# A change to a kernel

A Trainium2 kernel in raw Bass. Each change is traced through the code before it is run; then its result is given, and at the end why.

## The inputs

From the reference program:

~~~python
kernel_name = 'mk_early_fusion_d2_tok_img768_r4_841083'
~~~

The reference program's inputs, by name, type and shape:

~~~text
x: float32 [64, 3, 64, 64]
txt: float32 [64, 32, 192]
L0_tok_conv_w: float32 [192, 3, 16, 16]
L0_tok_conv_b: float32 [192]
L0_tok_pos_table: float32 [1024, 192]
L0_attn_ln1_w: float32 [192]
L0_attn_ln1_b: float32 [192]
L0_attn_ln2_w: float32 [192]
L0_attn_ln2_b: float32 [192]
L0_attn_decay: float32 [192]
L0_attn_first: float32 [192]
L0_attn_Wk_a: float32 [192, 192]
L0_attn_Wv_a: float32 [192, 192]
L0_attn_Wr_a: float32 [192, 192]
L0_attn_Wo_a: float32 [192, 192]
L0_attn_Wk_f: float32 [768, 192]
L0_attn_Wv_f: float32 [192, 768]
L0_attn_Wr_f: float32 [192, 192]
L0_ffn_w_fc: float32 [768, 192]
L0_ffn_b_fc: float32 [768]
L0_ffn_w_proj: float32 [192, 768]
L0_ffn_b_proj: float32 [192]
L0_ffn_alpha_e: float32 [3]
L0_ffn_alpha_r: float32 [3]
L1_attn_w_in: float32 [576, 192]
L1_attn_w_out: float32 [192, 192]
L1_ffn_router_w: float32 [8, 192]
L1_ffn_w1: float32 [8, 512, 192]
L1_ffn_w2: float32 [8, 192, 512]
~~~

## The kernel

This version passes the check below. Parts that the changes do not touch are left out, as marked.

~~~python
from contextlib import ExitStack
import numpy as np
import concourse.bass as bass
from concourse import mybir
# ... lines 5 to 10 stand in the diff
RMAX = bass.bass_isa.ReduceOp.max
RADD = bass.bass_isa.ReduceOp.add
P = 128
B, T, C = 64, 48, 192
TP, TX = 16, 32
HC = C // 2
NG, GB = 8, 8
GT = GB * T
NT = 3 * NG
KC = 768 // P
HID = 768
HCH = HID // P
ROWS = GB + GB // 2
TS = T + 1
EPS = 1e-5
NEG = -1e38
NH, DH = 12, 16
# ... lines 28 to 33 stand in the diff
NS = NP // 2
SETW = 2 * NH * T
BIAS_NAMES = ("conv_b",)
class Straight:
    def __init__(self, sem):
        self.sem, self.n = sem, 0
    def on(self, eng):
        self.eng = eng
        return self
    def did(self, ins):
        self.n += 1
        ins.then_inc(self.sem, 1)
    def settle(self):
        self.eng.wait_ge(self.sem, self.n)
class Steps:
    def __init__(self, eng, sem, per=0):
        self.eng, self.sem, self.per, self.base, self.n = eng, sem, per, 0, 0
    def turn(self, i):
        assert self.n in (0, self.per)
        self.base, self.n = i * self.per, 0
    def did(self, ins):
        self.n += 1
        ins.then_inc(self.sem, 1)
    def settle(self):
        self.eng.wait_ge(self.sem, self.base + self.n)
    def end(self):
        assert self.n == self.per, (self.n, self.per)
def bcast(ap, n, at):
    v = ap.unsqueeze(at)
# ... lines 63 to 75 stand in the diff
        H = sb("H", [P, NT, C])
        ident = sb("ident", [P, P])
        identb = sb("identb", [P, P], BF16)
        neghalf = sb("neghalf", [P, 16])
        stat = sb("stat", [P, 3, 6])
# ... lines 81 to 83 left out
        def norm(v, steps, src, dst, var_ready, rstd_ready, count, ready=None):
# ... lines 85 to 93 left out
            for j in range(3):
                ins = v.tensor_scalar(dst[:, j, :], src[:, j, :], mv[:, j, 0:1], rstd[:, j:j + 1],
                                      ALU.subtract, ALU.mult)
                if ready is None:
                    steps.did(ins)
                else:
                    ins.then_inc(ready, 1)
        def rsqrt(g, var_ready, rstd_ready, count):
# ... lines 102 to 108 stand in the diff
            MX = sb("MX", [P, 16], F32, att)
            wout = sb("wout", [HC, 2, C], BF16, att)
            Vi = sb("Vi", [P, NP, C], BF16, att)
            stage = ExitStack()
            with stage:
# ... lines 114 to 116 left out
                with real:
# ... lines 118 to 120 left out
                    ffn_and_project(nc, straight, passed, a, sem, sb, PS, H, ident, norm, rsqrt, Q, K, V, MX, SC, Qp, Kp)
                    quantise_qkv(nc, straight, passed, a, sem, sb, PS, SC, Q, K, V, Qp, Kp, Vi, wout, MX)
# ... lines 123 to 126 left out
                score_maximum(nc, straight, passed, sem, sb, PS, SC, Qp, Kp, Qs, Ks)
                softmax_rows(nc, straight, passed, sem, sb, PS, SC, Qp, Kp, Qs, Ks, E, RS)
                CTX = sb("CTX", [P, NP, C], F32, stage)
                context(nc, straight, passed, sem, sb, PS, SC, identb, E, RS, Vi, CTX)
                Y = E[:, 0:4, :].rearrange("p a n -> p (a n)").rearrange("p (j c) -> p j c", c=C)
                R = E[:, 4:8, :].rearrange("p a n -> p (a n)").rearrange("p (j c) -> p j c", c=C)
                project_out(nc, straight, passed, sem, sb, PS, SC, H, identb, norm, rsqrt, CTX, wout, Y, R)
# ... lines 134 to 144 stand in the diff
        def sb(name, shape, dt=F32):
            return sb_(name, shape, dt, scope)
        s = {n: sem("p2_" + n) for n in (
            "weights", "set_ready", "var", "rstd", "norm", "turned_f", "turned_g", "xf", "xg", "up", "gelu",
            "down", "h3", "qk", "qk_in", "v", "v_in", "f_dve", "g_dve", "m_dve", "wmaxes", "wmax_all",
            "zeros")}
        w0 = sb("w0", [HC, 2, HID])
        w1 = sb("w1", [P, HCH, C])
# ... lines 153 to 177 left out
        with nc.Block() as block:
            @block.sync
            def _(sp):
                def load(dst, src):
                    sp.dma_start(dst, src).then_inc(s["weights"], 16)
# ... lines 183 to 193 left out
            def _(gp):
                for x in (Qp, Kp):
                    gp.memset(x[:, :, :].rearrange("p c n -> p (c n)").bitcast(F32), 0.0).then_inc(s["zeros"], 1)
                gp.wait_ge(s["wmaxes"], 1)
                gp.partition_all_reduce(wmax[:, 1:2], wmax[:, 0:1], P, RMAX).then_inc(s["wmax_all"], 1)
                with gp.Fori(0, 2 * NG) as n:
                    rsqrt(gp, s["var"], s["rstd"], n + 1)
            @block.vector
            def _(v):
# ... lines 203 to 206 left out
                v.wait_ge(s["weights"], 16 * NW)
# ... lines 208 to 257 left out
                v.tensor_scalar(win[:, :, :], win[:, :, :], -MAGIC, None, ALU.add).then_inc(s["set_ready"], 1)
# ... lines 259 to 272 left out
                def norm_project(g, first=False):
                    proj.turn(g)
                    v.wait_ge(s["down"], g + 1)
# ... lines 276 to 285 left out
                def largest(g, behind):
                    maxima.turn(g)
                    v.wait_ge(s["norm"], (g + behind) * 6 + 6)
# ... lines 289 to 316 left out
            def _(pe):
                pe.wait_ge(s["set_ready"], 1)
                def turn(src, dst, turned):
                    for c in range(2):
                        for j in range(3):
                            mm = pe.transpose(dst[0:HC, c, j * P:(j + 1) * P], src[:, j, c * HC:(c + 1) * HC],
                                              ident[:, :])
                    mm.then_inc(turned, 1)
# ... lines 325 to 399 left out
def seen(eng, held):
    eng.sem_inc(held, 1)
(S_WIN, S_WOUT, S_Q, S_K, S_V, S_X, S_SCORE, S_ATT, S_CTX, S_Y, S_RN) = range(11)
class Scales:
    def __init__(self, v, steps, table):
        self.v, self.st, self.t = v, steps, table
    def col(self, k):
        return self.t[:, k:k + 1]
    def op(self, dst, src, s1, s2, op0, op1=None):
        if op1 is None:
            ins = self.v.tensor_scalar(self.col(dst), self.col(src), s1, None, op0)
        else:
            ins = self.v.tensor_scalar(self.col(dst), self.col(src), s1, s2, op0, op1)
# ... lines 413 to 417 left out
def quantise_qkv(nc, straight, passed, a, sem, sb_, PS, SC, Q, K, V, Qp, Kp, Vi, wout, MX):
    scope = ExitStack()
    with scope:
        def sb(name, shape, dt=F32):
            return sb_(name, shape, dt, scope)
# ... lines 423 to 442 left out
            def _(gp):
                gp.wait_ge(s["maxes"], 1)
                gp.partition_all_reduce(MX[:, 8:13], MX[:, 0:5], P, RMAX).then_inc(s["all"], 1)
# ... lines 446 to 490 left out
def score_maximum(nc, straight, passed, sem, sb_, PS, SC, Qp, Kp, Qs, Ks):
    scope = ExitStack()
# ... lines 493 to 498 left out
            def _(sp):
                for buf in range(2):
                    stage_qk(sp, Qp, Kp, Qs, Ks, buf, buf, s)
                with sp.Fori(1, NG // 2) as i:
                    for buf in range(2):
                        sp.wait_ge(s["used"], i * 2 + buf - 1)
                        stage_qk(sp, Qp, Kp, Qs, Ks, i * 2 + buf, buf, s)
# ... lines 506 to 520 left out
            def _(gp):
                gp.wait_ge(s["maxes"], 1)
                gp.partition_all_reduce(m[:, 3:4], m[:, 0:1], P, RMAX).then_inc(s["all"], 1)
# ... lines 524 to 528 left out
                loop = Steps(v, s["loop_dve"], 4)
# ... lines 530 to 552 left out
def softmax_rows(nc, straight, passed, sem, sb_, PS, SC, Qp, Kp, Qs, Ks, E, RS):
    scope = ExitStack()
    with scope:
        def sb(name, shape, dt=F32):
            return sb_(name, shape, dt, scope)
# ... lines 558 to 564 left out
            def _(sp):
                for buf in range(2):
                    stage_qk(sp, Qp, Kp, Qs, Ks, buf, buf, s)
                with sp.Fori(1, NG // 2) as i:
                    for buf in range(2):
                        sp.wait_ge(s["used"], i * 2 + buf - 1)
                        stage_qk(sp, Qp, Kp, Qs, Ks, i * 2 + buf, buf, s)
            @block.tensor
            def _(pe):
                with pe.Fori(0, NG // 2) as i:
                    for buf in range(2):
                        pe.wait_ge(s["staged%d" % buf], i * 32 + 32)
                        for half in range(2):
                            score_matmuls(pe, PS, Qs, Ks, buf, half).then_inc(s["scores"], 1)
                        pe.wait_ge(s["scores"], i * 4 + buf * 2 + 2)
                        pe.sem_inc(s["used"], 1)
                        pe.wait_ge(s["free"], i * 4 + buf * 2 + 2)
# ... lines 582 to 631 left out
def context(nc, straight, passed, sem, sb_, PS, SC, identb, E, RS, Vi, CTX):
    scope = ExitStack()
    with scope:
        def sb(name, shape, dt=F32):
            return sb_(name, shape, dt, scope)
# ... lines 637 to 643 left out
        with nc.Block() as block:
            @block.sync
            def _(sp):
                def stage(g):
                    for r0, r1, q0, w in ((0, PP, 0, 0), (0, T, 64, 1), (64, PP, 0, 1)):
                        sp.dma_start(Vs[r0:r1, w, :, :], Vi[q0:q0 + r1 - r0, bass.ds(g * 4, 4), :]
                                     ).then_inc(s["staged"], 16)
                stage(0)
                with sp.Fori(1, NG) as g:
                    sp.wait_ge(s["ctx"], g * 1)
                    stage(g)
# ... lines 655 to 665 left out
            def _(pe):
                with pe.Fori(0, NG) as g:
# ... lines 668 to 680 left out
                    for q in range(4):
                        pe.wait_ge(s["at"], g * 4 + q + 1)
                        seen(pe, passed)
                        for j in range(4):
                            for c in range(3):
                                for e in range(2):
                                    o, k, par = 64 * (j % 2), (j // 2) * 3 + c, j % 2
# ... lines 688 to 697 left out
            def _(act):
                with act.Fori(0, NG) as g:
                    for q in range(4):
                        act.wait_ge(s["turned"], g * 4 + q + 1)
# ... lines 702 to 704 left out
                    for par in range(2):
                        act.activation(CTX[0:PP, bass.ds(g * 4, 4), par * HC:(par + 1) * HC],
                                       PS[0:PP, 4 + par, 0:4 * HC].rearrange("p (q n) -> p q n", q=4),
                                       ACT.Identity).then_inc(s["ctx_in" if par else "free"], 1)
            @block.vector
            def _(v):
# ... lines 711 to 713 left out
                loop = Steps(v, s["loop_dve"], 1)
# ... lines 715 to 732 left out
                v.wait_ge(s["all"], 1)
# ... lines 734 to 740 left out
def project_out(nc, straight, passed, sem, sb_, PS, SC, H, identb, norm, rsqrt, CTX, wout, Y, R):
    scope = ExitStack()
    with scope:
        def sb(name, shape, dt=F32):
            return sb_(name, shape, dt, scope)
        s = {n: sem("p7_" + n) for n in ("loop_dve", "cf", "ci", "turned", "cT", "y", "y_in", "max", "var",
# ... lines 747 to 751 left out
        hn = sb("hn7", [P, 3, C])
        m = sb("m7", [P, 4])
        LOOP = 10
        with nc.Block() as block:
            @block.gpsimd
            def _(gp):
                with gp.Fori(0, NG) as g:
                    rsqrt(gp, s["var"], s["rstd"], g + 1)
                gp.wait_ge(s["maxes"], 1)
                gp.partition_all_reduce(m[:, 2:3], m[:, 0:1], P, RMAX).then_inc(s["all"], 1)
            @block.scalar
            def _(act):
                with act.Fori(0, NG) as g:
                    act.activation(cf[0:PP, :, :], CTX[0:PP, bass.ds(g * 4, 4), :], ACT.Identity,
                                   scale=SC[0:PP, 16:17], bias=SC[0:PP, 17:18]).then_inc(s["cf"], 1)
                    act.wait_ge(s["turned"], g + 1)
# ... lines 768 to 780 left out
            def _(pe):
                with pe.Fori(0, NG) as g:
# ... lines 783 to 789 left out
                    mm.then_inc(s["turned"], 1)
# ... lines 791 to 798 left out
            def _(v):
# ... lines 800 to 804 left out
                loop = Steps(v, s["loop_dve"], LOOP)
                with v.Fori(0, NG) as g:
                    loop.turn(g)
                    v.wait_ge(s["cf"], g + 1)
                    v.tensor_scalar(Ci[0:PP, :, :], cf[0:PP, :, :], -MAGIC, None, ALU.add).then_inc(s["ci"], 1)
# ... lines 810 to 812 left out
                    v.wait_ge(s["norm"], g * 3 + 3)
# ... lines 814 to 818 left out
                    v.tensor_reduce(m[:, 1:2],
                                    PS[:, 2:4, :].rearrange("p k (j c) -> p (k j) c", c=256)[:, 0:3, 0:C],
                                    AX.XY, ALU.max, apply_absolute_value=True).then_inc(s["max"], 1)
# ... lines 822 to 827 left out
                v.wait_ge(s["all"], 1)
# ... lines 829 to 834 left out
def batch_norm(nc, straight, passed, sem, sb_, PS, SC, H, Y, R):
    scope = ExitStack()
    with scope:
        def sb(name, shape, dt=F32):
            return sb_(name, shape, dt, scope)
        s = {n: sem("p8_" + n) for n in ("ones", "r", "mean", "centred", "square", "var", "vard", "pow",
                                         "maxes", "all", "pool")}
        ones = sb("ones8", [P, P])
        SQ = sb("SQ", [P, NT, C])
# ... lines 844 to 851 stand in the diff
                gp.memset(ones[:, :], 1.0 / (B * T)).then_inc(s["ones"], 1)
                gp.memset(nhalf[:, :], -0.5).then_inc(s["pool"], 1)
                gp.wait_ge(s["pool"], 1)
                gp.wait_ge(s["vard"], 1)
                gp.tensor_tensor(out=vr[:, :], in0=vr[:, :], in1=nhalf[:, :], op=ALU.pow).then_inc(s["pow"], 1)
                gp.wait_ge(s["maxes"], 1)
                gp.partition_all_reduce(m[:, 1:2], m[:, 0:1], P, RMAX).then_inc(s["all"], 1)
            @block.scalar
            def _(act):
                for k in range(NQ):
                    act.wait_ge(s["centred"], k + 1)
                    act.activation(SQ[:, k * QT:(k + 1) * QT, :], R[:, k * QT:(k + 1) * QT, :], ACT.Square
                                   ).then_inc(s["square"], 1)
            @block.tensor
            def _(pe):
                pe.wait_ge(s["ones"], 1)
                for n, (src, ready, done) in enumerate(((R, "r", "mean"), (SQ, "square", "var"))):
                    for k in range(NT):
                        if k % QT == 0:
                            pe.wait_ge(s[ready], k // QT + 1)
                        mm = pe.matmul(PS[:, n, 0:C], ones[:, :], src[:, k, :], start=k == 0, stop=k == NT - 1)
                    mm.then_inc(s[done], 1)
            @block.vector
            def _(v):
# ... lines 876 to 885 left out
                v.wait_ge(s["r"], NQ)
# ... lines 887 to 892 left out
                v.wait_ge(s["centred"], NQ)
# ... lines 894 to 898 left out
                v.wait_ge(s["all"], 1)
                st.did(v.tensor_scalar(SC[:, S_RN:S_RN + 1], m[:, 1:2], 1e-8, 1.0 / QMAX, ALU.max, ALU.mult))
                st.settle()
                sc.inverse(16, S_RN)
                st.did(v.tensor_scalar(R[:, :, :], R[:, :, :], SC[:, 16:17], MAGIC, ALU.mult, ALU.add))
                st.settle()
                st.did(v.tensor_scalar(R[:, :, :], R[:, :, :], -MAGIC, SC[:, S_RN:S_RN + 1], ALU.add, ALU.mult))
# ... lines 906 to 918 stand in the diff
        hn = sb("hn9", [P, 3, C])
# ... lines 920 to 951 stand in the diff
                        for j in range(3):
                            mm = pe.transpose(PS[0:HC, c, j * P:(j + 1) * P], hn[:, j, c * HC:(c + 1) * HC],
                                              ident[:, :])
                    mm.then_inc(s["turned"], 1)
                    pe.wait_ge(s["xs"], g * 2 + 2)
                    for j in range(3):
                        for c in range(2):
# ... lines 959 to 964 stand in the diff
                    act.wait_ge(s["turned"], g + 1)
                    for c in range(2):
# ... lines 967 to 975 stand in the diff
                    loop.did(v.tensor_scalar(hx[:, :, :], H[:, bass.ds(g * 3, 3), :], 1.0, None, ALU.mult))
                    loop.settle()
                    norm(v, loop, hx, hn, s["var"], s["rstd"], g + 1, s["norm"])
                    v.wait_ge(s["logits"], g + 1)
# ... lines 980 to 982 left out
                    v.tensor_tensor(lg[:, :, :], z, bcast(t3[:, 0, :], NE, 2), ALU.subtract
                                    ).then_inc(s["shifted"], 1)
                    v.wait_ge(s["exp"], g + 1)
                    loop.did(v.tensor_reduce(t3[:, 1, :], ex[:, :, :], AX.X, ALU.add))
                    loop.settle()
                    loop.did(v.reciprocal(t3[:, 2, :], t3[:, 1, :]))
                    loop.settle()
# ... lines 990 to 1001 stand in the diff
                for t in range(NT):
                    st.did(v.max(top[:, t, :], PR[:, t, :]))
                st.settle()
                for t in range(NT):
# ... lines 1006 to 1026 stand in the diff
                st.did(v.reciprocal(den[:, :], den[:, :]))
# ... lines 1028 to 1125 stand in the diff
        def sb(name, shape, dt=F32):
            return sb_(name, shape, dt, scope)
        px = sb("px", [P, KC, P])
        tb = sb("tb", [P, 2, C])
# ... lines 1130 to 1142 left out
        x0 = sb("x0", [P, 3, C])
        hn = sb("hn", [P, 3, C])
        hT = sb("hT", [HC, 2, GT])
# ... lines 1146 to 1164 left out
        x1 = sb("x1", [P, 3, C])
# ... lines 1166 to 1169 left out
        def rows(ps):
            return ps.rearrange("p k (r t) -> p (k r) t", t=64)
        def flat(ap):
            return ap.rearrange("p r t -> p (r t)")
# ... lines 1174 to 1183 left out
        with nc.Block() as block:
            @block.sync
            def _(sp):
                def load(dst, src):
                    sp.dma_start(dst, src).then_inc(s["weights"], 16)
# ... lines 1189 to 1208 left out
            def _(gp):
# ... lines 1210 to 1224 left out
                def front(g):
# ... lines 1226 to 1232 left out
                    gp.tensor_tensor(out=flat(E2[:, :, :]), in0=flat(KK[:, :, :]),
                                     in1=M[:, 1:1 + 2 * ROWS * TS], op=ALU.subtract).then_inc(s["d2"], 1)
# ... lines 1235 to 1253 left out
            def _(pe):
                pe.wait_ge(s["weights"], 16 * NW)
                pe.wait_ge(s["consts"], 1)
                def turn(src, ready, turned):
                    pe.wait_ge(*ready)
                    for c in range(2):
                        for j in range(3):
                            mm = pe.transpose(psT[0:HC, c, j * P:(j + 1) * P],
                                              src[:, j, c * HC:(c + 1) * HC], ident[:, :])
                    mm.then_inc(turned, 1)
# ... lines 1264 to 1281 left out
                def project(g):
                    pe.wait_ge(s["y"], g * 2 + 2)
                    for j, (Y, r0, nr) in enumerate(((YP, 0, 8), (YX, 0, 4), (YX, 4, 4))):
                        Y = Y[:, :, :]
                        up = Y[:, r0:r0 + nr, :].rearrange("p r t -> p (r t)")
# ... lines 1287 to 1333 left out
            def _(act):
                def load(dst, src):
                    act.dma_start(dst, src).then_inc(s["weights"], 16)
# ... lines 1337 to 1368 left out
                def turned(g):
# ... lines 1370 to 1379 left out
                def gates(g):
# ... lines 1381 to 1397 left out
            def _(v):
# ... lines 1399 to 1401 left out
                v.wait_ge(s["weights"], 16 * NW)
# ... lines 1403 to 1415 left out
                loop = Steps(v, s["loop_dve"], FRONT_DVE)
                back = Steps(v, s["back_dve"], BACK_DVE)
                def front(g):
# ... lines 1419 to 1432 left out
                    v.tensor_tensor(flat(E1[:, :, :]), flat(E1[:, :, :]), M[:, 1:1 + 2 * ROWS * TS],
                                    ALU.subtract).then_inc(s["e1"], 1)
# ... lines 1435 to 1474 left out
                def mixed(g):
# ... lines 1476 to 1480 left out
                    v.tensor_tensor(xh[:, :, :], x1[:, :, :], hc[:, :, :], ALU.add).then_inc(s["hc_free"], 1)
                def finish(g):
                    v.wait_ge(s["down"], g + 1)
# ... lines 1484 to 1499 left out
def _layouts(np_, i):
# ... lines 1501 to 1522 left out
    t["alpha_r"] = i["L0_ffn_alpha_r"].reshape(1, 3)
    t["b_fc"] = i["L0_ffn_b_fc"].reshape(HCH, P).T
    t["b_proj"] = i["L0_ffn_b_proj"].reshape(1, C)
    widths = np_.array([r * e for e in EMBEDS for r in RATIOS])
# ... lines 1527 to 1535 stand in the diff
def kernel(**inputs):
    import numpy as _np
    import concourse.bacc as _bacc
    from concourse import mybir as _mybir
    from concourse.bass_utils import run_bass_kernel_spmd as _run
    nc = _bacc.Bacc("TRN2", target_bir_lowering=False, num_devices=1)
    laid = _layouts(_np, {n: _np.asarray(v) for n, v in inputs.items()})
# ... lines 1543 to 1549 stand in the diff
    got[:, 0:TP] = o[:, 0].reshape(B, TP, C)
    got[:, TP:T] = o[:, 1:3].reshape(B, TX, C)
    return got
~~~

## The check

Each version is built for the chip and then run in the instruction-level simulator with its race detector on. The run must end, and the outputs must be finite and agree with the reference within bounds. A version can fail by a data race, a semaphore race, a deadlock, NaN or inf, wrong values, a read of memory that it has not written, or a refusal by the build. The simulator fills memory that was never written with NaN and refuses most reads of bytes that still belong to an earlier tile.

## Change 1, to the kernel above

~~~diff
--- before.py
+++ after.py
@@ -5,6 +5,7 @@
 F32 = mybir.dt.float32
 BF16 = mybir.dt.bfloat16
 U32 = mybir.dt.uint32
+I32 = mybir.dt.int32
 ALU = mybir.AluOpType
 ACT = mybir.ActivationFunctionType
 AX = mybir.AxisListType
@@ -28,6 +29,9 @@
 MAGIC = 12582912.0
 EMBEDS, RATIOS = (96, 144, 192), (2, 3, 4)
 NE, ID = 8, 512
+NQ = 4
+QT = NT // NQ
+NBLK = 2 * B * T // P + NE - 1
 QMAX = 127.0
 NP = B // 2
 PP = 112
@@ -63,13 +67,27 @@
     shape = list(v.shape)
     shape[at] = n
     return v.broadcast_to(shape)
-def program(nc, a, out):
+def program(nc, a, out, X_rows, Y_rows):
     ctx = ExitStack()
     with ctx:
         def sb(name, shape, dt=F32, scope=ctx):
             return scope.enter_context(nc.sbuf_tensor(name, shape, dt))
         def sem(name):
             return ctx.enter_context(nc.semaphore(name))
+        class EarlySems:
+            def __enter__(self):
+                self.scope, self.all = ExitStack(), []
+                return self
+            def __call__(self, name):
+                self.all.append(self.scope.enter_context(nc.semaphore(name)))
+                return self.all[-1]
+            def __exit__(self, *_):
+                with nc.Block() as block:
+                    @block.gpsimd
+                    def _(gp):
+                        for x in self.all:
+                            gp.sem_clear(x)
+                self.scope.close()
         PS = ctx.enter_context(nc.psum_tensor("PS", [P, 8, 512], F32))
         straight = Straight(sem("straight"))
         passed = sem("passed")
@@ -102,7 +120,8 @@
             g.wait_ge(var_ready, count)
             g.tensor_tensor(out=rstd[:, :], in0=varp[:, :], in1=neghalf[:, 0:3],
                             op=ALU.pow).then_inc(rstd_ready, 1)
-        embed_and_mix(nc, straight, passed, a, sem, sb, PS, H, ident, identb, neghalf, norm, rsqrt)
+        with EarlySems() as early:
+            embed_and_mix(nc, straight, passed, a, early, sb, PS, H, ident, identb, neghalf, norm, rsqrt)
         att = ExitStack()
         with att:
             SC = sb("SC", [P, 24], F32, att)
@@ -134,11 +153,14 @@
                 batch_norm(nc, straight, passed, sem, sb, PS, SC, H, Y, R)
         moe = ExitStack()
         with moe:
-            XT = sb("XT", [HC, 2, B * T], F32, moe)
-            G = sb("G", [P, NT, NE], F32, moe)
-            route(nc, straight, passed, a, sem, sb, PS, H, ident, norm, rsqrt, XT, G)
-            experts(nc, straight, passed, a, sem, sb, PS, H, XT, G)
-        nc_out(nc, sem, H, out)
+            GK = sb("GK", [P, 2, NT], F32, moe)
+            slots = sb("slots", [P, 2, NT], U32, moe)
+            owner = sb("owner", [P, NBLK], I32, moe)
+            W1 = sb("W1", [HC, NE * 2, ID], F32, moe)
+            W2 = sb("W2", [P, NE * 4, C], F32, moe)
+            route(nc, straight, passed, a, sem, sb, PS, H, ident, norm, rsqrt, W1, W2, GK, slots, owner, X_rows)
+            experts(nc, sem, sb, PS, ident, W1, W2, owner, X_rows, Y_rows)
+            combine(nc, passed, sem, sb, H, GK, slots, Y_rows, out)
 def ffn_and_project(nc, straight, passed, a, sem, sb_, PS, H, ident, norm, rsqrt, Q, K, V, MX, SC, Qp, Kp):
     scope = ExitStack()
     with scope:
@@ -844,8 +866,6 @@
         vr = sb("vr", [P, C])
         nhalf = sb("nhalf8", [P, C])
         m = sb("m8", [P, 2])
-        NQ = 4
-        QT = NT // NQ
         with nc.Block() as block:
             @block.gpsimd
             def _(gp):
@@ -906,13 +926,14 @@
                 st.settle()
                 st.did(v.tensor_tensor(H[:, :, :], H[:, :, :], R[:, :, :], ALU.add))
                 st.settle()
-def route(nc, straight, passed, a, sem, sb_, PS, H, ident, norm, rsqrt, XT, G):
+def route(nc, straight, passed, a, sem, sb_, PS, H, ident, norm, rsqrt, W1, W2, GK, slots, owner, X_rows):
     scope = ExitStack()
     with scope:
         def sb(name, shape, dt=F32):
             return sb_(name, shape, dt, scope)
         s = {n: sem("p9_" + n) for n in ("weights", "var", "rstd", "norm", "turned", "xs", "kept", "logits",
-                                         "shifted", "exp", "loop_dve", "part", "importance")}
+                                         "shifted", "exp", "loop_dve", "part", "importance", "experts",
+                                         "zero", "cleared", "chosen", "ranks", "slots", "sent")}
         rw = sb("rw", [HC, 2, NE])
         iota8 = sb("iota8", [P, NE])
         hx = sb("hx9", [P, 3, C])
@@ -920,32 +941,64 @@
         xs = sb("xs9", [HC, 2, GT])
         lg = sb("lg", [P, 3, NE])
         ex = sb("ex9", [P, 3, NE])
-        t3 = sb("t3", [P, 4, 3])
+        t3 = sb("t3", [P, 3, 3])
         PR = sb("PR", [P, NT, NE])
         top = sb("top", [P, NT, 8])
         idx = sb("idx", [P, NT, 8], U32)
         idf = sb("idf", [P, NT, 8])
         one = sb("one9", [P, 2, NT, NE])
         imp = sb("imp", [P, 2, NE])
+        G = sb("G", [P, NT, NE])
+        XN = sb("XN", [P, NT, C])
+        zero = sb("zero", [P, C])
+        tri = sb("tri", [P, P])
+        ones = sb("ones9", [P, P])
+        blocks = sb("blocks", [P, NBLK])
+        sel = sb("sel", [P, NT, NE])
+        tot = sb("tot", [P, NE, NT])
+        incl = sb("incl", [P, NE, NT])
+        off = sb("off", [P, NE, NT])
+        goon = sb("goon", [P, NE, NT])
+        nb = sb("nb", [P, 4, NE])
+        pick = sb("pick", [P, 2, NT, NE])
+        slf = sb("slf", [P, 2, NT])
+        own = sb("own", [P, NBLK, NE])
+        ownf = sb("ownf", [P, NBLK])
         den = sb("den9", [P, NT])
-        LOOP = 13
+        LOOP = 11
         with nc.Block() as block:
             @block.sync
             def _(sp):
                 sp.dma_start(rw[:, :, :], a["router"]).then_inc(s["weights"], 16)
                 sp.dma_start(iota8[:, :], a["iota8"].to_broadcast([P, NE])).then_inc(s["weights"], 16)
+                sp.dma_start(tri[:, :], a["tri"]).then_inc(s["weights"], 16)
+                sp.dma_start(blocks[:, :], a["blocks"].to_broadcast([P, NBLK])).then_inc(s["weights"], 16)
+                sp.wait_ge(s["zero"], 1)
+                sp.dma_start(X_rows.rearrange("(p b) c -> p b c", p=P), bcast(zero[:, :], NBLK, 1)
+                             ).then_inc(s["cleared"], 16)
+                sp.dma_start(W1[:, :, :], a["w1"]).then_inc(s["experts"], 16)
+                sp.dma_start(W2[:, :, :], a["w2"]).then_inc(s["experts"], 16)
+                sp.wait_ge(s["experts"], 32)
             @block.gpsimd
             def _(gp):
                 with gp.Fori(0, NG) as g:
                     rsqrt(gp, s["var"], s["rstd"], g + 1)
-                    gp.wait_ge(s["xs"], g * 2 + 2)
+                    gp.wait_ge(s["norm"], g * 3 + 3)
                     seen(gp, passed)
-                    gp.tensor_copy(XT[:, :, bass.ds(g * GT, GT)], xs[:, :, :]).then_inc(s["kept"], 1)
+                    gp.tensor_copy(XN[:, bass.ds(g * 3, 3), :], hn[:, :, :]).then_inc(s["kept"], 1)
                 gp.wait_ge(s["part"], 1)
                 gp.partition_all_reduce(imp[:, 1, :], imp[:, 0, :], P, RADD).then_inc(s["importance"], 1)
+                gp.wait_ge(s["slots"], 1)
+                gp.wait_ge(s["cleared"], 16)
+                gp.wait_ge(s["kept"], NG)
+                for t in range(NT):
+                    for k in range(2):
+                        gp.indirect_dma_start(X_rows, bass.IndirectOffsetOnAxis(slots[:, k, t:t + 1], 0),
+                                              XN[:, t, :], None).then_inc(s["sent"], 16)
+                gp.wait_ge(s["sent"], 16 * 2 * NT)
             @block.tensor
             def _(pe):
-                pe.wait_ge(s["weights"], 32)
+                pe.wait_ge(s["weights"], 64)
                 with pe.Fori(0, NG) as g:
                     pe.wait_ge(s["norm"], g * 3 + 3)
                     for c in range(2):
@@ -959,6 +1012,11 @@
                             mm = pe.matmul(PS[:, 2, j * NE:(j + 1) * NE], xs[:, c, j * P:(j + 1) * P], rw[:, c, :],
                                            start=c == 0, stop=c == 1)
                     mm.then_inc(s["logits"], 1)
+                pe.wait_ge(s["chosen"], 1)
+                for n, w in enumerate((tri, ones)):
+                    mm = pe.matmul(PS[:, 3 + n, 0:NT * NE], w[:, :], sel[:, :, :].rearrange("p t e -> p (t e)"),
+                                   start=True, stop=True)
+                mm.then_inc(s["ranks"], 1)
             @block.scalar
             def _(act):
                 with act.Fori(0, NG) as g:
@@ -967,9 +1025,13 @@
                         act.activation(xs[:, c, :], PS[0:HC, c, 0:GT], ACT.Identity).then_inc(s["xs"], 1)
                     act.wait_ge(s["shifted"], g + 1)
                     act.activation(ex[:, :, :], lg[:, :, :], ACT.Exp).then_inc(s["exp"], 1)
-                    act.wait_ge(s["kept"], g + 1)
             @block.vector
             def _(v):
+                st = straight.on(v)
+                v.memset(zero[:, :], 0.0).then_inc(s["zero"], 1)
+                st.did(v.memset(ones[:, :], 1.0))
+                st.did(v.memset(goon[:, :, 1:NT], 1.0))
+                st.did(v.memset(goon[:, :, 0:1], 0.0))
                 loop = Steps(v, s["loop_dve"], LOOP)
                 with v.Fori(0, NG) as g:
                     loop.turn(g)
@@ -990,12 +1052,9 @@
                     loop.did(v.tensor_tensor(PR[:, bass.ds(g * 3, 3), :], ex[:, :, :], bcast(t3[:, 2, :], NE, 2),
                                              ALU.mult))
                     loop.settle()
-                    v.wait_ge(s["norm"], g * 3 + 3)
-                    loop.did(v.memset(t3[:, 3, 0:1], 0.0))
-                    loop.did(v.memset(t3[:, 3, 1:2], 0.0))
+                    v.wait_ge(s["kept"], g + 1)
+                    seen(v, passed)
                     loop.end()
-                st = straight.on(v)
-                st.did(v.memset(idf[:, 0, 0:1], 0.0))
                 v.wait_ge(s["loop_dve"], LOOP * NG)
                 v.tensor_reduce(imp[:, 0, :], PR[:, :, :].rearrange("p t e -> p e t"), AX.X, ALU.add
                                 ).then_inc(s["part"], 1)
@@ -1006,21 +1065,65 @@
                     st.did(v.max_index(idx[:, t, :], top[:, t, :], PR[:, t, :]))
                 st.settle()
                 st.did(v.tensor_copy(idf[:, :, :], idx[:, :, :]))
-                v.wait_ge(s["importance"], 1)
-                st.did(v.tensor_scalar(imp[:, 0, :], imp[:, 1, :], -1.0, 1.0 - 0.9, ALU.add, ALU.mult))
-                st.settle()
-                st.did(v.tensor_scalar(imp[:, 0, :], imp[:, 0, :], 1.0, 0.01, ALU.add, ALU.add))
-                st.settle()
-                st.did(v.reciprocal(imp[:, 1, :], imp[:, 0, :]))
-                v.wait_ge(s["weights"], 32)
+                v.wait_ge(s["weights"], 64)
+                st.settle()
                 for k in range(2):
                     st.did(v.tensor_tensor(one[:, k, :, :], bcast(iota8[:, :], NT, 1),
                                            idf[:, :, k:k + 1].broadcast_to([P, NT, NE]), ALU.is_equal))
                 st.settle()
-                st.did(v.tensor_tensor(one[:, 0, :, :], one[:, 0, :, :], one[:, 1, :, :], ALU.add))
+                v.tensor_tensor(sel[:, :, :], one[:, 0, :, :], one[:, 1, :, :], ALU.add).then_inc(s["chosen"], 1)
+                v.wait_ge(s["ranks"], 1)
+                st.did(v.tensor_copy(tot[:, :, :], PS[:, 4, 0:NT * NE].rearrange("p (t e) -> p e t", e=NE)))
+                st.settle()
+                def flat(x):
+                    return x.rearrange("p e t -> p (e t)")
+                st.did(v.tensor_tensor_scan(flat(incl[:, :, :]), flat(goon[:, :, :]), flat(tot[:, :, :]), 0.0,
+                                            ALU.mult, ALU.add))
+                st.settle()
+                st.did(v.tensor_scalar(nb[:, 0, :], incl[:, :, NT - 1], 1.0 / P, (P - 1) / P - 0.5 + 0.5 / P,
+                                       ALU.mult, ALU.add))
+                st.did(v.tensor_tensor(off[:, :, :], incl[:, :, :], tot[:, :, :], ALU.subtract))
+                st.settle()
+                st.did(v.tensor_scalar(nb[:, 1, :], nb[:, 0, :], MAGIC, None, ALU.add))
+                st.settle()
+                st.did(v.tensor_scalar(nb[:, 0, :], nb[:, 1, :], -MAGIC, None, ALU.add))
+                st.settle()
+                st.did(v.tensor_tensor_scan(nb[:, 2, :], ones[:, 0:NE], nb[:, 0, :], 0.0, ALU.mult, ALU.add))
+                st.settle()
+                st.did(v.tensor_tensor(nb[:, 3, :], nb[:, 2, :], nb[:, 0, :], ALU.subtract))
+                st.settle()
+                st.did(v.scalar_tensor_tensor(off[:, :, :], bcast(nb[:, 3, :], NT, 2), float(P), off[:, :, :],
+                                              ALU.mult, ALU.add))
+                st.settle()
+                st.did(v.tensor_tensor(off[:, :, :], off[:, :, :],
+                                       PS[:, 3, 0:NT * NE].rearrange("p (t e) -> p e t", e=NE), ALU.add))
+                st.settle()
+                for k in range(2):
+                    st.did(v.tensor_tensor(pick[:, k, :, :], one[:, k, :, :],
+                                           off[:, :, :].rearrange("p e t -> p t e"), ALU.mult))
+                st.settle()
+                for k in range(2):
+                    st.did(v.tensor_reduce(slf[:, k, :], pick[:, k, :, :], AX.X, ALU.add))
+                st.settle()
+                v.tensor_copy(slots[:, :, :], slf[:, :, :]).then_inc(s["slots"], 1)
+                st.did(v.tensor_tensor(own[:, :, :], bcast(blocks[:, :], NE, 2), bcast(nb[:, 2, :], NBLK, 1),
+                                       ALU.is_ge))
+                st.settle()
+                st.did(v.tensor_reduce(ownf[:, :], own[:, :, :], AX.X, ALU.add))
+                st.settle()
+                st.did(v.tensor_scalar(ownf[:, :], ownf[:, :], float(NE - 1), None, ALU.min))
+                st.settle()
+                st.did(v.tensor_copy(owner[:, :], ownf[:, :]))
+                v.wait_ge(s["importance"], 1)
+                st.did(v.tensor_scalar(imp[:, 0, :], imp[:, 1, :], -1.0, 1.0 - 0.9, ALU.add, ALU.mult))
+                st.settle()
+                st.did(v.tensor_scalar(imp[:, 0, :], imp[:, 0, :], 1.0, 0.01, ALU.add, ALU.add))
+                st.settle()
+                st.did(v.reciprocal(imp[:, 1, :], imp[:, 0, :]))
+                st.settle()
                 st.did(v.tensor_tensor(PR[:, :, :], PR[:, :, :], bcast(imp[:, 1, :], NT, 1), ALU.mult))
                 st.settle()
-                st.did(v.tensor_tensor(PR[:, :, :], PR[:, :, :], one[:, 0, :, :], ALU.mult))
+                st.did(v.tensor_tensor(PR[:, :, :], PR[:, :, :], sel[:, :, :], ALU.mult))
                 st.settle()
                 st.did(v.tensor_reduce(den[:, :], PR[:, :, :], AX.X, ALU.add))
                 st.settle()
@@ -1028,98 +1131,164 @@
                 st.settle()
                 st.did(v.tensor_tensor(G[:, :, :], PR[:, :, :], bcast(den[:, :], NE, 2), ALU.mult))
                 st.settle()
-def experts(nc, straight, passed, a, sem, sb_, PS, H, XT, G):
+                for k in range(2):
+                    st.did(v.tensor_tensor(pick[:, k, :, :], one[:, k, :, :], G[:, :, :], ALU.mult))
+                st.settle()
+                for k in range(2):
+                    st.did(v.tensor_reduce(GK[:, k, :], pick[:, k, :, :], AX.X, ALU.add))
+                st.settle()
+def experts(nc, sem, sb_, PS, ident, W1, W2, owner, X_rows, Y_rows):
     scope = ExitStack()
     with scope:
         def sb(name, shape, dt=F32):
             return sb_(name, shape, dt, scope)
-        s = {n: sem("p10_" + n) for n in ("w0", "w1", "up", "silu", "down", "acc", "gates")}
-        w1s = sb("w1s", [HC, 2, 2, ID])
-        w2s = sb("w2s", [P, 2, 4, C])
-        hb = sb("hb", [P, 2, 4, 512])
-        Ge = sb("Ge", [P, 2, NT])
-        NB = B * T // 512
+        s = {n: sem("p10_" + n) for n in ("x0", "x1", "turned", "xT", "up", "silu", "h_turned", "hT", "down", "y",
+                                          "y_out0", "y_out1")}
+        xb = sb("xb", [P, 2, C])
+        xT = sb("xT10", [HC, 2, 2, P])
+        h = sb("h10", [P, 2, ID])
+        hT = sb("hT10", [P, 2, ID])
+        yb = sb("yb", [P, 2, C])
+        def steps(eng, step, first, last):
+            for b in range(first):
+                step(b, b % 2, b // 2)
+            with eng.Fori(first // 2, last // 2) as i:
+                for par in range(2):
+                    step(i * 2 + par, par, i)
+            for b in range(last, NBLK):
+                step(b, b % 2, b // 2)
+        def static(b):
+            return isinstance(b, int)
         with nc.Block() as block:
             @block.sync
             def _(sp):
-                def load(e, buf):
-                    sp.dma_start(w1s[:, buf, :, :], a["w1"][bass.ds(e, 1)].rearrange("e p c n -> p (e c) n")
-                                 ).then_inc(s["w%d" % buf], 16)
-                    sp.dma_start(w2s[:, buf, :, :], a["w2"][bass.ds(e, 1)].rearrange("e p c n -> p (e c) n")
-                                 ).then_inc(s["w%d" % buf], 16)
-                load(0, 0)
-                load(1, 1)
-                with sp.Fori(1, NE // 2) as i:
-                    for buf in range(2):
-                        sp.wait_ge(s["down"], (i * 2 + buf - 1) * NB)
-                        load(i * 2 + buf, buf)
+                def load(b, par, n):
+                    if not static(b) or b >= 2:
+                        sp.wait_ge(s["turned"], b - 1)
+                    sp.dma_start(xb[:, par, :], X_rows[bass.ds(b * P, P), :]).then_inc(s["x%d" % par], 16)
+                steps(sp, load, 2, NBLK - 1)
+            @block.gpsimd
+            def _(gp):
+                def store(b, par, n):
+                    gp.wait_ge(s["y"], b + 1)
+                    gp.dma_start(Y_rows[bass.ds(b * P, P), :], yb[:, par, :]).then_inc(s["y_out%d" % par], 16)
+                steps(gp, store, 2, NBLK - 1)
+                for par in range(2):
+                    gp.wait_ge(s["y_out%d" % par], 16 * ((NBLK + 1 - par) // 2))
             @block.tensor
             def _(pe):
-                with pe.Fori(0, NE // 2) as i:
-                    for buf in range(2):
-                        e = i * 2 + buf
-                        pe.wait_ge(s["w%d" % buf], i * 32 + 32)
-                        def up(b):
-                            for m in range(4):
-                                if b:
-                                    pe.wait_ge(s["silu"], (e * NB + b - 1) * 4 + m + 1)
-                                for c in range(2):
-                                    mm = pe.matmul(PS[:, m, :], w1s[:, buf, c, m * P:(m + 1) * P],
-                                                   XT[:, c, b * 512:(b + 1) * 512], start=c == 0, stop=c == 1)
-                                mm.then_inc(s["up"], 1)
-                        def down(b):
-                            pe.wait_ge(s["silu"], (e * NB + b + 1) * 4)
-                            if b >= 2:
-                                pe.wait_ge(s["acc"], e * NB + b - 1)
-                            for t in range(4):
-                                for m in range(4):
-                                    mm = pe.matmul(PS[:, 4 + 2 * (b % 2) + t // 2, (t % 2) * 256:(t % 2) * 256 + C],
-                                                   hb[:, b % 2, m, t * P:(t + 1) * P], w2s[:, buf, m, :],
-                                                   start=m == 0, stop=m == 3)
-                            mm.then_inc(s["down"], 1)
-                        up(0)
-                        for b in range(1, NB):
-                            up(b)
-                            down(b - 1)
-                        down(NB - 1)
-                        pe.wait_ge(s["acc"], (e + 1) * NB)
+                def turn(b, par, n):
+                    pe.wait_ge(s["x%d" % par], n * 16 + 16)
+                    for c in range(2):
+                        mm = pe.transpose(PS[0:HC, par, c * P:(c + 1) * P], xb[:, par, c * HC:(c + 1) * HC],
+                                          ident[:, :])
+                    mm.then_inc(s["turned"], 1)
+                def up(b, par, e):
+                    pe.wait_ge(s["xT"], b + 1)
+                    for c in range(2):
+                        mm = pe.matmul(PS[:, 2 + par, :], xT[:, par, c, :],
+                                       W1[:, bass.ds(e * 2 + c, 1), :].rearrange("p a n -> p (a n)"),
+                                       start=c == 0, stop=c == 1)
+                    mm.then_inc(s["up"], 1)
+                def turn_hidden(b, par):
+                    pe.wait_ge(s["silu"], b + 1)
+                    for m in range(4):
+                        mm = pe.transpose(PS[:, 4 + par, m * P:(m + 1) * P], h[:, par, m * P:(m + 1) * P],
+                                          ident[:, :])
+                    mm.then_inc(s["h_turned"], 1)
+                def down(b, par, e):
+                    pe.wait_ge(s["hT"], b + 1)
+                    if not static(b) or b >= 2:
+                        pe.wait_ge(s["y"], b - 1)
+                    for m in range(4):
+                        mm = pe.matmul(PS[:, 6 + par, 0:C], hT[:, par, m * P:(m + 1) * P],
+                                       W2[:, bass.ds(e * 4 + m, 1), :].rearrange("p a n -> p (a n)"),
+                                       start=m == 0, stop=m == 3)
+                    mm.then_inc(s["down"], 1)
+                def expert(b):
+                    return pe.value_load(owner[0:1, bass.ds(b, 1)], min_val=0, max_val=NE - 1)
+                def step(b, par, n):
+                    turn_hidden(b, par)
+                    if not static(b) or b + 1 < NBLK:
+                        up(b + 1, 1 - par, expert(b + 1))
+                    down(b, par, expert(b))
+                    if not static(b) or b + 2 < NBLK:
+                        turn(b + 2, par, n + 1)
+                turn(0, 0, 0)
+                turn(1, 1, 0)
+                up(0, 0, expert(0))
+                steps(pe, step, 2, NBLK - 3)
             @block.scalar
             def _(act):
-                with act.Fori(0, NE // 2) as i:
-                    for buf in range(2):
-                        e = i * 2 + buf
-                        for b in range(NB):
-                            for m in range(4):
-                                act.wait_ge(s["up"], (e * NB + b) * 4 + m + 1)
-                                if b >= 2 and m == 0:
-                                    act.wait_ge(s["down"], e * NB + b - 1)
-                                act.activation(hb[:, b % 2, m, :], PS[:, m, :], ACT.Silu).then_inc(s["silu"], 1)
-                        act.wait_ge(s["down"], (e + 1) * NB)
+                def taken(b, par, n):
+                    act.wait_ge(s["turned"], b + 1)
+                    if not static(b) or b >= 2:
+                        act.wait_ge(s["up"], b - 1)
+                    act.activation(xT[:, par, :, :], PS[0:HC, par, 0:2 * P].rearrange("p (c n) -> p c n", c=2),
+                                   ACT.Copy).then_inc(s["xT"], 1)
+                def silu(b, par, n):
+                    act.wait_ge(s["up"], b + 1)
+                    if not static(b) or b >= 2:
+                        act.wait_ge(s["h_turned"], b - 1)
+                    act.activation(h[:, par, :], PS[:, 2 + par, :], ACT.Silu).then_inc(s["silu"], 1)
+                def step(b, par, n):
+                    silu(b - 1, 1 - par, n)
+                    taken(b, par, n)
+                taken(0, 0, 0)
+                taken(1, 1, 0)
+                silu(0, 0, 0)
+                silu(1, 1, 0)
+                taken(2, 0, 1)
+                silu(2, 0, 1)
+                taken(3, 1, 1)
+                with act.Fori(2, (NBLK - 1) // 2) as i:
+                    for par in range(2):
+                        step(i * 2 + par, par, i)
+                step(NBLK - 1, 0, NBLK // 2)
+                silu(NBLK - 1, 0, NBLK // 2)
             @block.vector
             def _(v):
-                with v.Fori(0, NE // 2) as i:
-                    for buf in range(2):
-                        e = i * 2 + buf
-                        v.tensor_scalar(Ge[:, buf, :].unsqueeze(2), G[:, :, bass.ds(e, 1)], 1.0, None, ALU.mult
-                                        ).then_inc(s["gates"], 1)
-                        v.wait_ge(s["gates"], e + 1)
-                        for b in range(NB):
-                            v.wait_ge(s["down"], e * NB + b + 1)
-                            for t in range(4):
-                                k = b * 4 + t
-                                ins = v.scalar_tensor_tensor(
-                                    H[:, k, :], PS[:, 4 + 2 * (b % 2) + t // 2, (t % 2) * 256:(t % 2) * 256 + C],
-                                    Ge[:, buf, k:k + 1], H[:, k, :], ALU.mult, ALU.add)
-                            ins.then_inc(s["acc"], 1)
-                        v.wait_ge(s["acc"], (e + 1) * NB)
-def nc_out(nc, sem, H, out):
-    stored = sem("stored")
-    with nc.Block() as block:
-        @block.sync
-        def _(sp):
-            sp.dma_start(out[:, 0:NT // 2, :], H[:, 0:NT // 2, :]).then_inc(stored, 16)
-            sp.dma_start(out[:, NT // 2:, :], H[:, NT // 2:, :]).then_inc(stored, 16)
-            sp.wait_ge(stored, 32)
+                def step(b, par, n):
+                    v.wait_ge(s["h_turned"], b + 1)
+                    if not static(b) or b >= 2:
+                        v.wait_ge(s["down"], b - 1)
+                    v.tensor_copy(hT[:, par, :], PS[:, 4 + par, :]).then_inc(s["hT"], 1)
+                    v.wait_ge(s["down"], b + 1)
+                    if not static(b) or b >= 2:
+                        v.wait_ge(s["y_out%d" % par], n * 16)
+                    v.tensor_copy(yb[:, par, :], PS[:, 6 + par, 0:C]).then_inc(s["y"], 1)
+                steps(v, step, 2, NBLK - 1)
+def combine(nc, passed, sem, sb_, H, GK, slots, Y_rows, out):
+    scope = ExitStack()
+    with scope:
+        s = {n: sem("p11_" + n) for n in ["rows%d" % q for q in range(NQ)] + ["added", "stored"]}
+        yk = sb_("yk", [P, 2, NT, C], F32, scope)
+        with nc.Block() as block:
+            @block.gpsimd
+            def _(gp):
+                for q in range(NQ):
+                    for t in range(q * QT, (q + 1) * QT):
+                        for k in range(2):
+                            gp.indirect_dma_start(yk[:, k, t, :], None, Y_rows,
+                                                  bass.IndirectOffsetOnAxis(slots[:, k, t:t + 1], 0)
+                                                  ).then_inc(s["rows%d" % q], 16)
+            @block.vector
+            def _(v):
+                for q in range(NQ):
+                    v.wait_ge(s["rows%d" % q], 16 * 2 * QT)
+                    for k in range(2):
+                        for t in range(q * QT, (q + 1) * QT):
+                            ins = v.scalar_tensor_tensor(H[:, t, :], yk[:, k, t, :], GK[:, k, t:t + 1], H[:, t, :],
+                                                         ALU.mult, ALU.add)
+                        ins.then_inc(s["added"], 1)
+                        v.wait_ge(s["added"], 2 * q + k + 1)
+            @block.sync
+            def _(sp):
+                for q in range(NQ):
+                    sp.wait_ge(s["added"], 2 * q + 2)
+                    sp.dma_start(out[:, q * QT:(q + 1) * QT, :], H[:, q * QT:(q + 1) * QT, :]
+                                 ).then_inc(s["stored"], 16)
+                sp.wait_ge(s["stored"], 16 * NQ)
 def embed_and_mix(nc, straight, passed, a, sem, sb_, PS, H, ident, identb, neghalf, norm, rsqrt):
     scope = ExitStack()
     with scope:
@@ -1527,9 +1696,11 @@
     t["hmask"] = (np_.arange(HID).reshape(HCH, P).T[:, :, None] < widths).astype(np_.float32)
     t["cut"] = (np_.arange(P)[:, None] < EMBEDS[1] - HC).astype(np_.float32)
     t["iota8"] = np_.arange(NE, dtype=np_.float32).reshape(1, NE)
+    t["tri"] = np_.triu(np_.ones((P, P), np_.float32), 1)
+    t["blocks"] = np_.arange(NBLK, dtype=np_.float32).reshape(1, NBLK)
     t["router"] = fold(i["L1_ffn_router_w"])
-    t["w1"] = i["L1_ffn_w1"].transpose(0, 2, 1).reshape(NE, 2, HC, ID).transpose(0, 2, 1, 3)
-    t["w2"] = i["L1_ffn_w2"].transpose(0, 2, 1).reshape(NE, 4, P, C).transpose(0, 2, 1, 3)
+    t["w1"] = i["L1_ffn_w1"].transpose(0, 2, 1).reshape(NE * 2, HC, ID).transpose(1, 0, 2)
+    t["w2"] = i["L1_ffn_w2"].transpose(0, 2, 1).reshape(NE * 4, P, C).transpose(1, 0, 2)
     df = np_.stack([i["L0_attn_decay"], i["L0_attn_first"]])
     t["decfirst"] = np_.stack([df[:, 0:P], np_.concatenate([df[:, P:C], df[:, P:C]], 1)], 2).transpose(1, 0, 2)
     return {n: np_.ascontiguousarray(v) for n, v in t.items()}
@@ -1543,7 +1714,8 @@
     a = {n: nc.dram_tensor("in_" + n, v.shape, _mybir.dt.from_np(v.dtype), kind="ExternalInput").ap()
          for n, v in laid.items()}
     out = nc.dram_tensor("out_dram", (P, NT, C), F32, kind="ExternalOutput").ap()
-    program(nc, a, out)
+    rows = [nc.dram_tensor(n, (NBLK * P, C), F32, kind="Internal").ap() for n in ("x_rows", "y_rows")]
+    program(nc, a, out, *rows)
     r = _run(nc, [{"in_" + n: v for n, v in laid.items()}], core_ids=[0])
     o = r.results[0]["out_dram"].reshape(P, NG, 3, C).transpose(1, 2, 0, 3)
     got = _np.empty((B, T, C), _np.float32)
~~~

### Trace

1. Inventory in diff order.
 - `I32`, `NQ=4`, `QT=6`, `NBLK=2*3072//128+7=55`; batch_norm uses the module's NQ, QT.
 - `EarlySems` clears and frees embed_and_mix's semaphores.
 - moe scope: GK, slots, owner, W1, W2; DRAM X_rows, Y_rows.
 - route: new tiles, DMAs of tri and blocks, the zero fill, W1/W2 loads, XN copy, banks 3 and 4, slot arithmetic, 48 scatters.
 - experts: a pipeline over 55 blocks with all eight banks.
 - combine: 48 gathers, adds into H, four stores.
 - `_layouts`: tri, blocks, w1, w2; kernel: two Internal DRAM tensors of 7040 rows.

2. EarlySems. Is a clear unordered with an increment? `__exit__` opens a new `nc.Block()` after embed_and_mix's own block, and its `gp.sem_clear(x)` precedes every later block. `straight` and `passed` are not in `self.all`, so their running counts survive. Embed's final waits are left out. Nothing printed leaves an increment pending.

3. Space: W1 is 16·512·4 = 32768 bytes, W2 32·192·4 = 24576, H 18432, XN 18432. Route's other tiles add about 25 KB, so the total is far below the limit.

4. Route loop. Norm's three increments go to `norm`; gp waits `g*3+3`, copies hn to XN and increments `kept`. Vector waits `kept >= g+1` before the next norm rewrites hn. At g=0 that is 1, at g=7 it is 8. PE's reads of hn are covered by Vector's wait on `logits`.
 LOOP falls from 13 to 11, and exactly two `loop.did` memsets of t3 were removed; t3 now has rows 0 to 2 and no row 3 use remains.

5. Scalar lost its wait on `kept`. Can xs be overwritten while read? Only PE still reads xs. Transposes of g+1 need norm g+1, which Vector gives after `logits >= g+1`. Scalar writes xs only after `turned >= g+2`, so the chain orders it. Exp writes ex after `shifted`, which Vector issues after its settled read of the previous ex.

6. Weights: four DMAs give 64, and both waits now say 64. `ones` and `goon` are memset with `st.did`; the settles before `chosen` cover them, so PE reads ones after they land. `zero` reaches sp through s["zero"].

7. Rank arithmetic. `triu(...,1)` gives tri[p,m]=1 for p<m, so bank 3 holds the exclusive rank within a tile, and bank 4 tile totals. Each output is 192 columns, one bank. Vector reads after `ranks`, set by the last matmul. The scan multiplies state by goon, 0 at t=0, so each expert restarts.
 Rounding: a count of 128k gives k+0.496, which rounds to k; 128k+1 gives k+0.504, which rounds to k+1. Zero gives zero. The ceiling is right.
 The block sum is at most (6144+8·127)/128 = 55.9, hence 55, so every slot is below 7040. off is block start·128 plus earlier tiles plus bank 3. The final offset add has one PSUM input, within the rule that the Trainium skill's PSUM page gives for Vector. Each dependent operation has a settle between.

8. Owner: for block b it counts experts whose inclusive end is <= b, clipped to 7. If expert 0 has 6 blocks, block 5 gives 0 and block 6 gives 1. Unused blocks use expert 7 with rows of zeros. `pick` is reused for gates only after slf was settled. PR is scaled after `importance`, which gp gives after `part`. The final GK reduce is settled.

9. Scatter. gp waits `slots`, `cleared >= 16` and `kept >= 8`, so the zero fill lands first and XN is complete. Do two scatters touch the same row? Slots are distinct: a token's two choices name different experts, and ranks within an expert are unique. The Trainium skill's DMA page asks for unique indices in one DMA, which holds. Their order does not matter for memory if the detector follows the real indices; the code cannot show that it does. The final wait is 16·48 = 768, the full count.

10. Experts, loads. Load b waits `turned >= b-1`, the transpose of b-2, before reusing xb[par]. Loop bounds: sp, gp and Vector do 0,1, then Fori(1,27) for 2..53, then 54. PE does 0,1, Fori(1,26) for 2..51, then 52..54. x semaphores are per parity with one DMA in flight each: b=4 waits 48, b=54 waits 448.

11. Experts, bank reuse. turn(b+2) rewrites bank par after up(b+1) waited `xT >= b+2`, so taken(b) and taken(b+1) ended. up(b+1) rewrites the bank of b-1 after turn_hidden(b) waited `silu >= b+1`. turn_hidden(b) rewrites 4+par after down(b-2) waited `hT >= b-1`. down(b) waits `y >= b-1` for 6+par. No bank has two engines at once.
 SBUF: taken waits up b-1, silu waits h_turned b-1, hT waits down b-1, yb waits y_out n*16. Each matches the reader of b-2.

12. Deadlock? Scalar runs taken 0, 1; silu 0, 1; taken 2, silu 2, taken 3. silu(1) needs up(1), in PE step 0 after silu(0) and taken(1): met. taken(2) needs turn(2), at the end of step 0 after Vector's hT(0): met. silu(2) needs up(2) in step 1, needing taken(2): met. Later, silu(b-1) needs only taken(b-1) and silu(b-2). Fori(2,27) covers 4..53, then step(54) runs silu(53), taken(54), and silu(54) ends. PE's step 54 skips up and turn; step 53 skips turn. Stores end at 28·16 and 27·16, matching the parities.

13. Weight indexing: w1 becomes [96,16,512] with index e*2+c, w2 [128,32,192] with index e*4+m. value_load bounds e to 0..7. Owner was written in the previous block. Whether the register allocator accepts every value_load is not shown.

14. Combine: every Y row was stored before gp left the experts block. Each quarter waits 16·12 = 192 on its own semaphore. The k=1 adds wait `added >= 2q+1` before rereading H, and the store waits 2q+2. Row order and GK match the same slots.

15. Weighing. No fault follows from any step. The riskiest access is the set of indirect writes to X_rows beside each other and after the zero fill; `gp.wait_ge(s["cleared"], 16)` and the distinct slots close it, and the 768 wait closes its readers. The forecast is a pass, with remaining doubt over how the detector and builder treat indirect DMAs and dynamic operands.

Verdict before the run: it passes the check (chance of passing: 77 in 100).

### Result

The version passed the check.

## Why change 1 passed

A near version failed with a data race:

~~~text
RaceCondition: Single-core race (core 0)
READ(idf) without proper synchronization with prior op WRITE(idf) which is DVE instruction #1244, but this READ is only synchronized with DVE instructions through #1243.
Prior Instruction I-3521 : DVE TensorCopy wait:S[straight]>=172 out=[dt.float32@idf_set:[[192, 128], [1, 192]]] in=[dt.uint32@idx_set:[[192, 128], [1, 192]]]  update:S[straight]++1
Current Instruction I-3523 : DVE TensorTensor wait:S[p9_weights]>=64 out=[dt.float32@one9_set:[[384, 128], [1, 192]]] in=[dt.float32@iota8_set:[[8, 128], [0, 24], [1, 8]], dt.float32@idf_set:[[192, 128], [8, 24], [0, 8]]] op=AluOpType.is_equal  update:S[straight]++1
~~~

From that version to this one:

~~~diff
--- before.py
+++ after.py
@@ -1067,4 +1067,5 @@
                 st.did(v.tensor_copy(idf[:, :, :], idx[:, :, :]))
                 v.wait_ge(s["weights"], 64)
+                st.settle()
                 for k in range(2):
                     st.did(v.tensor_tensor(one[:, k, :, :], bcast(iota8[:, :], NT, 1),
~~~

The easiest place to break is where Vector turns the top-2 indices into one-hot masks. `st.did(v.tensor_copy(idf[:, :, :], idx[:, :, :]))` is followed by two `is_equal` operations that read `idf`.

Before the change, the `imp` block stood between them. Its `st.settle()` calls waited on `straight`, so they covered the copy as well. The change moves that block below the slot arithmetic, and those settles go with it. The new `st.settle()` after `v.wait_ge(s["weights"], 64)` takes their place.

The near version lacks only that line. Its message names the pair. I-3521 writes `idf` and increments `straight`. I-3523 reads `idf` but waits only on `S[p9_weights]>=64`, so it is synchronised with DVE only through #1243, while the write is #1244. The weights semaphore is raised by the sync queue's loads and says nothing of Vector's copy.

The deciding rule is that a Vector read of bytes written by an earlier Vector instruction needs a wait that covers that write, or an explicit drain, between them. It comes from the message. The Trainium skill's VectorE page agrees: the DRAIN does not make a same-engine read-after-write safe. There, the tail of a tile just written was measured stale. The near version on a chip is not run.

The trace in hindsight. The forecast was right, but no step quotes the settle between the `idf` copy and its readers. Step 7's "Each dependent operation has a settle between" is about the rank arithmetic that follows, so the most fragile pair was not closed by name.

Step 12 is false in "silu(b-1) needs only taken(b-1) and silu(b-2)". silu(b-1) also waits `h_turned >= b-2`. PE must pass down(b-3), which waits `hT >= b-2`, and turn(b-1) before up(b-1). The order still progresses.

Step 3's "about 25 KB" recounts to 23,228 bytes without `XN`.

Step 2 rested partly on left-out lines. The pass settles for the checker the doubts about indirect DMAs in step 9 and `value_load` in step 13.

To carry over. When a block is moved from between a Vector write and a Vector read of the same tile, check that a wait that covers the write, or an explicit drain, still stands between them. A wait on the semaphore of a DMA whose issuer had not waited for the Vector write does not cover that write.
